# A change to a kernel

A Trainium2 kernel in Tile for eight cores. Each change is traced through the code before it is run; then its result is given, and at the end why.

## The inputs

From the reference program:

~~~python
kernel_name = 'mk_adaln_d1_jaxref_r8_ef8d47'
~~~

The reference program's inputs, by name, type and shape, before any split over the cores:

~~~text
L0_attn_x: bfloat16 [16, 256, 128]
L0_attn_inW_f: bfloat16 [512, 128]
L0_attn_convW_f: bfloat16 [256, 1, 4]
L0_attn_convB_f: bfloat16 [256]
L0_attn_xpW_f: bfloat16 [40, 256]
L0_attn_dtW_f: bfloat16 [256, 8]
L0_attn_dtB_f: bfloat16 [256]
L0_attn_Alog_f: bfloat16 [256, 16]
L0_attn_Dp_f: bfloat16 [256]
L0_attn_outW_f: bfloat16 [128, 256]
L0_attn_inW_b: bfloat16 [512, 128]
L0_attn_convW_b: bfloat16 [256, 1, 4]
L0_attn_convB_b: bfloat16 [256]
L0_attn_xpW_b: bfloat16 [40, 256]
L0_attn_dtW_b: bfloat16 [256, 8]
L0_attn_dtB_b: bfloat16 [256]
L0_attn_Alog_b: bfloat16 [256, 16]
L0_attn_Dp_b: bfloat16 [256]
L0_attn_outW_b: bfloat16 [128, 256]
L0_ffn_router_w: bfloat16 [8, 128]
L0_ffn_w1: bfloat16 [8, 128, 256]
L0_ffn_w2: bfloat16 [8, 256, 128]
L0_c: bfloat16 [16, 128]
L0_wmod: bfloat16 [128, 768]
~~~

## The kernel

This version passes the check below.

~~~python
from concourse import mybir
import concourse.bass as bass
AF = mybir.ActivationFunctionType
ALU = mybir.AluOpType
BF = mybir.dt.bfloat16
F32 = mybir.dt.float32
U32 = mybir.dt.uint32
def input_shard_spec():
    ax = ("core_a", "core_b", "hbm")
    return {"L0_attn_x": (ax, None, None), "L0_c": (ax, None)}
def kernel(tc, ins, outs):
    nc = tc.nc
    I = {k[3:]: v for k, v in ins.items()}
    out = outs[0]
    S = ("f", "b")
    W = lambda name, s: I[f"attn_{name}_{s}"]
    with tc.sbuf_pool(name="const", bufs=1) as cp, \
            tc.sbuf_pool(name="work", bufs=1) as wp, \
            tc.tile_pool(name="scratch", bufs=1, space=bass.MemoryType.DRAM) as dp, \
            tc.tile_pool(name="psum", bufs=2, space=bass.MemoryType.PSUM) as pp:
        def big(name):
            return pp.tile([128, 1024], F32, name=name, tag="big")
        def acc(name):
            return pp.tile([128, 512], F32, name=name, tag="acc")
        def misc(name):
            return pp.tile([128, 512], F32, name=name, tag="misc")
        def k1(shape, dt, name):
            return wp.tile(shape, dt, name=name, tag="k1", bufs=14)
        with tc.manual_schedule():
            body(nc, tc, I, S, W, out, cp, wp, dp, big, acc, misc, k1)
def body(nc, tc, I, S, W, out, cp, wp, dp, big, acc, misc, k1):
    crow = cp.tile([2, 128], BF, name="crow")
    rowsA = cp.tile([4, 128], BF, name="rowsA")
    rowsB = cp.tile([8, 128], BF, name="rowsB")
    x_sb = cp.tile([128, 4, 128], BF, name="x_sb")
    cw = cp.tile([128, 4, 4], BF, name="cw")
    wmod = cp.tile([128, 768], BF, name="wmod")
    al = cp.tile([128, 4, 16], BF, name="al")
    w1 = cp.tile([128, 8, 256], BF, name="w1")
    w2 = cp.tile([128, 16, 128], BF, name="w2")
    rw = cp.tile([8, 128], BF, name="rw")
    inw, xpn, dtn, own = {}, {}, {}, {}
    for s in S:
        inw[s] = k1([128, 4, 128], BF, f"inw_{s}")
        xpn[s] = cp.tile([40, 256], BF, name=f"xpn_{s}")
        dtn[s] = cp.tile([128, 2, 8], BF, name=f"dtn_{s}")
        own[s] = cp.tile([128, 256], BF, name=f"own_{s}")
    def ld_cw(eng, i):
        eng.dma_start(out=cw[:, 2 * i:2 * i + 2, :],
                      in_=W("convW", S[i])[:, :, :].rearrange("(c p) o k -> p c (o k)", p=128))
    def ld_row(eng, t, r, ap):
        eng.dma_start(out=t[r:r + 2, :], in_=ap.rearrange("(c p) -> c p", c=2))
    def ld_inw(s):
        nc.sync.dma_start(out=inw[s][:], in_=W("inW", s)[:, :].rearrange("(c p) d -> p c d", p=128))
    def ld_small(i):
        s = S[i]
        nc.sync.dma_start(out=xpn[s][:], in_=W("xpW", s)[:, :])
        nc.sync.dma_start(out=dtn[s][:], in_=W("dtW", s)[:, :].rearrange("(c p) r -> p c r", p=128))
        nc.sync.dma_start(out=al[:, 2 * i:2 * i + 2, :], in_=W("Alog", s)[:, :].rearrange("(c p) n -> p c n", p=128))
    nc.sync.dma_start(out=x_sb[:].rearrange("p (b j) d -> p b (j d)", b=2),
                      in_=I["attn_x"][:, :, :].rearrange("b (p j) d -> p b (j d)", j=2))
    nc.sync.dma_start(out=crow[:], in_=I["c"][:, :])
    ld_cw(nc.sync, 0)
    ld_inw("f")
    nc.sync.dma_start(out=wmod[:], in_=I["wmod"][:, :])
    ld_small(0)
    ld_inw("b")
    ld_cw(nc.sync, 1)
    ld_small(1)
    for r, (nm, s) in enumerate((("convB", "b"), ("dtB", "b"), ("Dp", "f"), ("Dp", "b"))):
        ld_row(nc.sync, rowsB, 2 * r, W(nm, s)[:])
    for s in S:
        nc.sync.dma_start(out=own[s][:], in_=W("outW", s)[:, :])
    nc.sync.dma_start(out=rw[:], in_=I["ffn_router_w"][:, :])
    ones = cp.tile([128, 128], F32, name="ones")
    nc.vector.memset(ones[:], 1.0)
    ident = cp.tile([128, 128], BF, name="ident")
    identf = cp.tile([128, 128], F32, name="identf")
    for t in (ident, identf):
        nc.gpsimd.affine_select(t[:], ones[:], pattern=[[1, 128]], compare_op=ALU.is_equal,
                                fill=0.0, base=0, channel_multiplier=-1)
    ld_row(nc.gpsimd, rowsA, 0, W("convB", "f")[:])
    ld_row(nc.gpsimd, rowsA, 2, W("dtB", "f")[:])
    warm = cp.tile([128, 512], BF, name="warm")
    nc.vector.memset(warm[:], 0.0)
    hpad = cp.tile([128, 2, 262], BF, name="hpad")
    nc.vector.memset(hpad[:, :, 0:3], 0.0)
    nc.vector.memset(hpad[:, :, 259:262], 0.0)
    nhalf = cp.tile([128, 4], F32, name="nhalf")
    nc.vector.memset(nhalf[:], -0.5)
    xpT, dtT = {}, {}
    for s in S:
        xpT[s] = cp.tile([128, 2, 48], BF, name=f"xpT_{s}")
        dtT[s] = cp.tile([8, 256], BF, name=f"dtT_{s}")
        nc.vector.memset(xpT[s][:, :, 24:32], 0.0)
    pw = big("ps_warm")
    def warmup(n, w=512):
        for _ in range(n):
            nc.tensor.matmul(pw[:, 0:w], lhsT=warm[:, 0:128], rhs=warm[:, 0:w], start=True, stop=True)
    warmup(5)
    diagc = {0: None, 1: None}
    for i in range(2):
        diagc[i] = wp.tile([128, 2, 4, 128], BF, name=f"diagc{i}", tag="k2", bufs=2)
    def mk_diagc(i, cs):
        for c in cs:
            nc.gpsimd.affine_select(diagc[i][:, c, :, :], cw[:, 2 * i + c, :].unsqueeze(2).to_broadcast([128, 4, 128]),
                                    pattern=[[0, 4], [1, 128]], compare_op=ALU.is_equal,
                                    fill=0.0, base=0, channel_multiplier=-1)
    csil = cp.tile([128, 2], F32, name="csil")
    ps = misc("ps_c")
    nc.tensor.matmul(ps[:, 0:2], lhsT=crow[:], rhs=ident[0:2, 0:2], start=True, stop=True)
    nc.scalar.activation(csil[:], ps[:, 0:2], AF.Silu)
    mk_diagc(0, (0,))
    st = wp.tile([128, 4, 6], F32, name="st")
    mv = wp.tile([128, 4, 2], F32, name="mv")
    ve = wp.tile([128, 4], F32, name="ve")
    rstd = wp.tile([128, 4], F32, name="rstd")
    for b in range(2):
        for j in (2 * b, 2 * b + 1):
            nc.vector.bn_stats(st[:, j, :], x_sb[:, j, :])
        for j in (2 * b, 2 * b + 1):
            nc.vector.bn_aggr(mv[:, j, :], st[:, j, :])
        nc.vector.tensor_scalar_add(ve[:, 2 * b:2 * b + 2], mv[:, 2 * b:2 * b + 2, 1], 1e-5)
        nc.gpsimd.tensor_tensor(rstd[:, 2 * b:2 * b + 2], ve[:, 2 * b:2 * b + 2], nhalf[:, 0:2], ALU.pow)
        if b == 0:
            mk_diagc(0, (1,))
    mk_diagc(1, (0, 1))
    cs3 = cp.tile([128, 3, 2], BF, name="cs3")
    cr = wp.tile([128, 2, 2], F32, name="cr")
    nc.vector.tensor_copy(cs3[:, 0, :], csil[:])
    nc.vector.tensor_sub(cr[:, 0, :], csil[:], cs3[:, 0, :])
    nc.vector.tensor_copy(cs3[:, 1, :], cr[:, 0, :])
    nc.vector.tensor_sub(cr[:, 1, :], cr[:, 0, :], cs3[:, 1, :])
    nc.vector.tensor_copy(cs3[:, 2, :], cr[:, 1, :])
    psm = big("ps_mod")
    mod = cp.tile([128, 12], F32, name="mod")
    sc1 = cp.tile([128, 4], F32, name="sc1")
    sa = lambda b: mod[:, b:b + 1]
    sb = lambda b: mod[:, 6 + b:7 + b]
    def mod_mm(js):
        for j in js:
            for k in range(3):
                nc.tensor.matmul(psm[:, 2 * j:2 * j + 2], lhsT=wmod[:, 128 * j:128 * j + 128], rhs=cs3[:, k, :],
                                 start=(k == 0), stop=(k == 2))
    cxw, zw = {}, {}
    for s in S:
        cxw[s] = cp.tile([128, 2, 4, 128], BF, name=f"cxw_{s}")
        zw[s] = cp.tile([128, 256], BF, name=f"zw_{s}")
    def prep_conv(i, c, eng):
        s = S[i]
        ps = acc("ps_cx")
        nc.tensor.matmul(ps[:], lhsT=inw[s][:, c, :], rhs=diagc[i][:, c, :, :].rearrange("p k e -> p (k e)"),
                         start=True, stop=True)
        eng(cxw[s][:, c, :, :].rearrange("p k e -> p (k e)"), ps[:])
    def prep_z(s, eng, pool):
        ps = pool("ps_zw")
        for c in range(2):
            nc.tensor.matmul(ps[:, 128 * c:128 * c + 128], lhsT=inw[s][:, 2 + c, :], rhs=ident[:],
                             start=True, stop=True)
        eng(zw[s][:], ps[:, 0:256])
    def prep_small(i, eng, pool):
        s = S[i]
        ps = pool("ps_xp")
        for c in range(2):
            nc.tensor.matmul(ps[:, 40 * c:40 * c + 40], lhsT=xpn[s][:, 128 * c:128 * c + 128],
                             rhs=ident[0:40, 0:40], start=True, stop=True)
        for c in range(2):
            nc.tensor.matmul(ps[0:8, 128 + 128 * c:256 + 128 * c], lhsT=dtn[s][:, c, :], rhs=ident[:],
                             start=True, stop=True)
        pv = ps[:, 0:80].rearrange("p (c e) -> p c e", c=2)
        eng(xpT[s][:, :, 0:24], pv[:, :, 0:24])
        eng(xpT[s][:, :, 32:48], pv[:, :, 24:40])
        eng(dtT[s][:], ps[0:8, 128:384])
    xh = wp.tile([128, 4, 128], BF, name="xh")
    def ln_x(b):
        for j in range(2):
            q = 2 * b + j
            nc.vector.tensor_scalar(xh[:, q, :], x_sb[:, q, :], mv[:, q, 0:1], rstd[:, q:q + 1],
                                    ALU.subtract, ALU.mult)
    def ln_T(b, ps):
        for j in range(2):
            nc.tensor.matmul(ps[:, 128 * j:128 * j + 128], lhsT=xh[:, 2 * b + j, :], rhs=ident[:], start=True, stop=True)
    def ln_h(b, ps):
        nc.vector.tensor_scalar(hpad[:, b, 3:259].rearrange("p (t j) -> p j t", j=2),
                                ps[:, 0:256].rearrange("p (j t) -> p j t", j=2),
                                sc1[:, b:b + 1], sa(b), ALU.mult, ALU.add)
    vecA = cp.tile([128, 4], F32, name="vecA")
    vecB = cp.tile([128, 8], F32, name="vecB")
    convB = lambda i, c: vecA[:, c:c + 1] if i == 0 else vecB[:, c:c + 1]
    dtB = lambda i, c: vecA[:, 2 + c:3 + c] if i == 0 else vecB[:, 2 + c:3 + c]
    Dp = lambda i, c: vecB[:, 4 + 2 * i + c:5 + 2 * i + c]
    warmup(1)
    prep_conv(0, 0, nc.scalar.copy)
    ln_x(0)
    ps0 = misc("ps_xT")
    ln_T(0, ps0)
    mod_mm((0, 1))
    nc.vector.tensor_scalar_add(sc1[:, 0:2], psm[:, 2:4], 1.0)
    nc.vector.tensor_copy(mod[:, 0:2], psm[:, 0:2])
    ln_h(0, ps0)
    prep_conv(0, 1, nc.scalar.copy)
    ps = acc("ps_rowsA")
    nc.tensor.matmul(ps[:, 0:4], lhsT=rowsA[:], rhs=ident[0:4, 0:4], start=True, stop=True)
    nc.scalar.copy(vecA[:], ps[:, 0:4])
    ln_x(1)
    ps1 = misc("ps_xT")
    ln_T(1, ps1)
    ln_h(1, ps1)
    u, sz, delta, duT, dtt, dB, cbc, ct, Bt = {}, {}, {}, {}, {}, {}, {}, {}, {}
    for s in S:
        for c in range(2):
            u[s, c] = cp.tile([128, 512], BF, name=f"u_{s}{c}")
            delta[s, c] = cp.tile([128, 512], F32, name=f"delta_{s}{c}")
            sz[s, c] = cp.tile([128, 512], BF, name=f"sz_{s}{c}")
        dtt[s] = cp.tile([8, 512], BF, name=f"dtt_{s}")
        ct[s] = cp.tile([48, 512], BF, name=f"ct_{s}")
        Bt[s] = cp.tile([128, 4, 16], BF, name=f"Bt_{s}")
    def bsl(bs):
        return slice(256 * bs[0], 256 * bs[-1] + 256)
    def u_mm(i, c, bs, ps):
        s = S[i]
        for n, b in enumerate(bs):
            for k in range(4):
                o = k if s == "f" else 6 - k
                nc.tensor.matmul(ps[:, 256 * n:256 * n + 256], lhsT=cxw[s][:, c, k, :], rhs=hpad[:, b, o:o + 256],
                                 start=(k == 0), stop=(k == 3))
    def u_silu(i, c, bs, ps):
        nc.scalar.activation(u[S[i], c][:, bsl(bs)], ps[:, 0:256 * len(bs)], AF.Silu, bias=convB(i, c))
    def z_mm(s, c, ps):
        nc.tensor.matmul(ps[:], lhsT=zw[s][:, 128 * c:128 * c + 128], rhs=hpad[:, :, 3:259], start=True, stop=True)
    def z_silu(s, c, ps):
        nc.scalar.activation(sz[s, c][:], ps[:], AF.Silu)
    def dc_mm(s, bs, ps):
        for c in range(2):
            nc.tensor.matmul(ps[0:48, 0:256 * len(bs)], lhsT=xpT[s][:, c, :], rhs=u[s, c][:, bsl(bs)],
                             start=(c == 0), stop=(c == 1))
    def dtt_cp(s, bs, ps, eng):
        eng(dtt[s][:, bsl(bs)], ps[0:8, 0:256 * len(bs)])
    def ct_cp(s, bs, ps):
        nc.vector.tensor_copy(ct[s][32:48, bsl(bs)], ps[32:48, 0:256 * len(bs)])
    def c_bcast(s, b, split):
        cd = dp.tile([16, 256], BF, name=f"cd_{s}{b}")
        nc.sync.dma_start(out=cd[:], in_=ct[s][32:48, 256 * b:256 * b + 256])
        cbc[s, b] = cp.tile([128, 16, 256], BF, name=f"cbc_{s}{b}", tag="cbc", bufs=3)
        n = 16 // split
        for g in range(split):
            nc.sync.dma_start(out=cbc[s, b][:, n * g:n * g + n, :],
                              in_=cd[n * g:n * g + n, :].unsqueeze(0).to_broadcast([128, n, 256]))
    def B_mm(s, bs, ps):
        for b in bs:
            for k in range(2):
                q = 2 * b + k
                for c in range(2):
                    nc.tensor.matmul(ps[:, 16 * q:16 * q + 16], lhsT=u[s, c][:, 128 * q:128 * q + 128],
                                     rhs=xpT[s][:, c, 8:24], start=(c == 0), stop=(c == 1))
    def B_cp(s, bs, ps):
        q = slice(2 * bs[0], 2 * bs[-1] + 2)
        nc.vector.tensor_copy(Bt[s][:, q, :].rearrange("p a n -> p (a n)"), ps[:, 16 * q.start:16 * q.stop])
    def B_diag(s, b, split):
        for k in range(2):
            dB[s, 2 * b + k] = cp.tile([128, 16, 128], BF, name=f"dB_{s}{2 * b + k}", tag="dB", bufs=6)
        n = 16 // split
        for g in range(split):
            for k in range(2):
                nc.gpsimd.affine_select(dB[s, 2 * b + k][:, n * g:n * g + n, :],
                                        Bt[s][:, 2 * b + k, n * g:n * g + n].unsqueeze(2).to_broadcast([128, n, 128]),
                                        pattern=[[0, n], [1, 128]], compare_op=ALU.is_equal,
                                        fill=0.0, base=0, channel_multiplier=-1)
    def dt_mm(s, c, bs, ps):
        nc.tensor.matmul(ps[:, 0:256 * len(bs)], lhsT=dtT[s][:, 128 * c:128 * c + 128], rhs=dtt[s][:, bsl(bs)],
                         start=True, stop=True)
    def sp_act(i, c, bs, ps):
        nc.scalar.activation(delta[S[i], c][:, bsl(bs)], ps[:, 0:256 * len(bs)], AF.Softplus, bias=dtB(i, c))
    def du_mul(s, b):
        r = []
        for c in range(2):
            d = wp.tile([128, 256], BF, name=f"du{c}", tag=f"du{c}", bufs=2)
            nc.vector.tensor_mul(d[:], delta[s, c][:, 256 * b:256 * b + 256], u[s, c][:, 256 * b:256 * b + 256])
            r.append(d)
        return r
    def du_T(s, b, du, eng, ps):
        duT[s, b] = cp.tile([128, 2, 256], BF, name=f"duT_{s}{b}")
        for c in range(2):
            for k in range(2):
                nc.tensor.matmul(ps[:, 256 * k + 128 * c:256 * k + 128 * c + 128],
                                 lhsT=du[c][:, 128 * k:128 * k + 128], rhs=ident[:], start=True, stop=True)
        eng(duT[s, b][:].rearrange("p a d -> p (a d)"), ps[:])
    A = cp.tile([128, 4, 16], F32, name="A")
    def mk_A(i):
        ea = wp.tile([128, 32], F32, name=f"ea{i}")
        nc.scalar.activation(ea[:], al[:, 2 * i:2 * i + 2, :].rearrange("p a n -> p (a n)"), AF.Exp)
        nc.scalar.activation(A[:, 2 * i:2 * i + 2, :].rearrange("p a n -> p (a n)"), ea[:], AF.Copy, scale=-1.0)
    vcopy = nc.vector.tensor_copy
    for b in range(2):
        for c in range(2):
            ps = acc("ps_u")
            u_mm(0, c, (b,), ps)
            u_silu(0, c, (b,), ps)
        if b == 0:
            prep_small(0, vcopy, misc)
            prep_z("f", vcopy, misc)
    psr = misc("ps_rowsB")
    nc.tensor.matmul(psr[:, 0:8], lhsT=rowsB[:], rhs=ident[0:8, 0:8], start=True, stop=True)
    vcopy(vecB[:], psr[:, 0:8])
    psd0 = misc("ps_dc")
    dc_mm("f", (0,), psd0)
    dtt_cp("f", (0,), psd0, vcopy)
    for c in range(2):
        ps = acc("ps_z")
        z_mm("f", c, ps)
        z_silu("f", c, ps)
    psb = misc("ps_B")
    B_mm("f", (0,), psb)
    B_cp("f", (0,), psb)
    B_diag("f", 0, 4)
    ct_cp("f", (0,), psd0)
    c_bcast("f", 0, 4)
    psd1 = misc("ps_dc")
    dc_mm("f", (1,), psd1)
    dtt_cp("f", (1,), psd1, vcopy)
    spd = [acc("ps_dt"), acc("ps_dt")]
    for b in range(2):
        for c in range(2):
            nc.tensor.matmul(spd[c][:, 256 * b:256 * b + 256], lhsT=dtT["f"][:, 128 * c:128 * c + 128],
                             rhs=dtt["f"][:, 256 * b:256 * b + 256], start=True, stop=True)
            nc.scalar.activation(delta["f", c][:, 256 * b:256 * b + 256], spd[c][:, 256 * b:256 * b + 256],
                                 AF.Softplus, bias=dtB(0, c))
    mod_mm((2, 3, 4, 5))
    vcopy(mod[:, 2:12], psm[:, 2:12])
    psb = misc("ps_B")
    B_mm("f", (1,), psb)
    B_cp("f", (1,), psb)
    ct_cp("f", (1,), psd1)
    c_bcast("f", 1, 1)
    nc.sync.dma_start(out=w1[:], in_=I["ffn_w1"][:, :, :].rearrange("e d f -> d e f"))
    nc.sync.dma_start(out=w2[:], in_=I["ffn_w2"][:, :, :].rearrange("e (c p) d -> p (e c) d", p=128))
    mk_A(0)
    psc = big("ps_cxb")
    for c in range(2):
        nc.tensor.matmul(psc[:, 512 * c:512 * c + 512], lhsT=inw["b"][:, c, :],
                         rhs=diagc[1][:, c, :, :].rearrange("p k e -> p (k e)"), start=True, stop=True)
    vcopy(cxw["b"][:, 0, :, :].rearrange("p k e -> p (k e)"), psc[:, 0:512])
    du = du_mul("f", 0)
    du_T("f", 0, du, vcopy, misc("ps_duT"))
    groups = [(i, c, g) for i in range(2) for c in range(2) for g in range(4)]
    SEQ = [(0, 0), (1, 0), (0, 1), (2, 0), (1, 1), (3, 0), (2, 1), (4, 0), (3, 1), (5, 0), (6, 0), (4, 1), (7, 0)]
    SEQ += [(q, 0) for q in range(8, 16)] + [(q, 1) for q in (5, 6, 7)] + [(q, 1) for q in range(8, 16)]
    ON_DVE = {1, 4, 10, 11, 16, 17, 20, 22, 31}
    NOW = {20, 31}
    dA, pbs, hs, hcs, yps, yg = {}, {}, {}, {}, {}, {}
    dgD = cp.tile([128, 4, 128], BF, name="dgD")
    halves = []
    def exps(q, bs, ks=range(4)):
        i, c, g = groups[q]
        s = S[i]
        if (q, bs[0]) not in dA:
            if len(bs) == 2:
                t = wp.tile([128, 2, 4, 256], F32, name="dA", tag="dA", bufs=6)
            else:
                if not halves:
                    p = wp.tile([128, 2, 4, 256], F32, name="dA", tag="dA", bufs=6)
                    halves.extend([p[:, 0:1, :, :], p[:, 1:2, :, :]])
                t = halves.pop(0)
            rc = 0 if s == "f" else 255
            nc.vector.memset(t[:, :, :, rc:rc + 1], 0.0)
            for n, b in enumerate(bs):
                dA[q, b] = t[:, n, :, :]
            dA["t", q, bs[0]] = t
        t = dA["t", q, bs[0]]
        lo = 1 if s == "f" else 0
        src = delta[s, c][:].rearrange("p (b t) -> p b t", b=2)
        for k in ks:
            nc.scalar.activation(t[:, :, k, lo:lo + 255], src[:, bs[0]:bs[-1] + 1, lo:lo + 255], AF.Exp,
                                 scale=A[:, 2 * i + c, 4 * g + k:4 * g + k + 1])
    def dbu(k):
        q, b = SEQ[k]
        i, c, g = groups[q]
        s = S[i]
        pb = big("ps_dbu")
        pbs[k] = pb
        pv = pb[:].rearrange("p (n t) -> p n t", n=4)
        for h in range(2):
            for k_ in range(2):
                nc.tensor.matmul(pv[:, 2 * h:2 * h + 2, 128 * k_:128 * k_ + 128],
                                 lhsT=duT[s, b][:, k_, 128 * c:128 * c + 128],
                                 rhs=dB[s, 2 * b + k_][:, 4 * g + 2 * h:4 * g + 2 * h + 2, :], start=True, stop=True)
    def scan(k):
        q, b = SEQ[k]
        s = S[groups[q][0]]
        pb = pbs[k]
        h_ = wp.tile([128, 1024], BF, name="h_", tag="h_", bufs=3)
        hs[k] = h_
        a_ = dA[q, b].rearrange("p n t -> p (n t)")
        nsp = 4 if k in (0, 13) else 1
        for m in range(nsp):
            sl = slice(1024 // nsp * m, 1024 // nsp * (m + 1))
            if s == "f":
                nc.vector.tensor_tensor_scan(h_[:, sl], a_[:, sl], pb[:, sl], 0.0, ALU.mult, ALU.add)
            else:
                nc.vector.tensor_tensor_scan(h_[:, sl][:, ::-1], a_[:, sl][:, ::-1], pb[:, sl][:, ::-1], 0.0,
                                             ALU.mult, ALU.add)
    def hc(k):
        q, b = SEQ[k]
        i, c, g = groups[q]
        hcs[k] = wp.tile([128, 1024], BF, name="hc", tag="hc", bufs=4)
        eng = nc.vector if k in ON_DVE else nc.gpsimd
        eng.tensor_mul(hcs[k][:], hs[k][:], cbc[S[i], b][:, 4 * g:4 * g + 4, :].rearrange("p n t -> p (n t)"))
    def ysum(k):
        q, b = SEQ[k]
        i, c, g = groups[q]
        if g == 0:
            yps[b] = acc("ps_y")
            nc.tensor.matmul(yps[b][:, 0:256], lhsT=dgD[:, 2 * i + c, :], rhs=u[S[i], c][:, 256 * b:256 * b + 256],
                             start=True, stop=False)
        nc.tensor.matmul(yps[b][:, 0:256], lhsT=ident[:], rhs=warm[:, 0:256], start=False, stop=False)
        for m in range(4):
            nc.tensor.matmul(yps[b][:, 0:256], lhsT=ident[:], rhs=hcs[k][:, 256 * m:256 * m + 256],
                             start=False, stop=(g == 3 and m == 3))
    def ygate(k):
        q, b = SEQ[k]
        i, c, g = groups[q]
        if g == 3:
            yg[b, i, c] = wp.tile([128, 256], BF, name=f"yg{b}{i}{c}")
            nc.vector.tensor_mul(yg[b, i, c][:], yps[b][:, 0:256], sz[S[i], c][:, 256 * b:256 * b + 256])
    exps(0, (0,))
    exps(1, (0,))
    dbu(0)
    B_diag("f", 1, 1)
    nc.gpsimd.affine_select(dgD[:], vecB[:, 4:8].unsqueeze(2).to_broadcast([128, 4, 128]),
                            pattern=[[0, 4], [1, 128]], compare_op=ALU.is_equal,
                            fill=0.0, base=0, channel_multiplier=-1)
    exps(0, (1,))
    exps(2, (0, 1))
    gates = cp.tile([128, 4], F32, name="gates")
    hga = cp.tile([128, 2], F32, name="hga")
    dga = cp.tile([128, 2, 128], BF, name="dga")
    owT = cp.tile([128, 2, 2, 2, 128], BF, name="owT")
    gbb = cp.tile([128, 2, 128], F32, name="gbb")
    rT = cp.tile([128, 8], F32, name="rT")
    iota8 = cp.tile([128, 8], F32, name="iota8")
    def bg_gates():
        P = nc.gpsimd
        P.tensor_scalar(sc1[:, 2:4], mod[:, 8:10], 1.0, None, ALU.add)
        gt = wp.tile([128, 3, 4], F32, name="gt")
        for i, col in enumerate((4, 10)):
            g = mod[:, col:col + 2]
            sl = slice(2 * i, 2 * i + 2)
            P.tensor_scalar(gt[:, 0, sl], g, 0.0, 2.0, ALU.is_ge, ALU.mult)
            P.tensor_scalar(gt[:, 0, sl], gt[:, 0, sl], -1.0, None, ALU.add)
            P.tensor_tensor(gt[:, 1, sl], g, gt[:, 0, sl], ALU.mult)
            P.tensor_scalar(gt[:, 1, sl], gt[:, 1, sl], 0.25, None, ALU.max)
            P.tensor_tensor(gates[:, sl], gt[:, 1, sl], gt[:, 0, sl], ALU.mult)
        P.tensor_scalar(hga[:], gates[:, 0:2], 0.5, None, ALU.mult)
        P.affine_select(dga[:], hga[:].unsqueeze(2).to_broadcast([128, 2, 128]),
                        pattern=[[0, 2], [1, 128]], compare_op=ALU.is_equal,
                        fill=0.0, base=0, channel_multiplier=-1)
        P.iota(iota8[:], pattern=[[1, 8]], base=0, channel_multiplier=0, allow_small_or_imprecise_dtypes=True)
    def bg_ow(i):
        ps = misc("ps_ow")
        for c in range(2):
            nc.tensor.matmul(ps[:, 256 * c:256 * c + 256], lhsT=own[S[i]][:, 128 * c:128 * c + 128],
                             rhs=dga[:].rearrange("p b o -> p (b o)"), start=True, stop=True)
        nc.scalar.copy(owT[:, :, i, :, :].rearrange("p b c o -> p c b o"),
                       ps[:].rearrange("p (c b o) -> p c b o", c=2, b=2))
    def bg_gb():
        dg = wp.tile([128, 2, 128], F32, name="dg")
        for b in range(2):
            nc.scalar.activation(dg[:, b, :], identf[:], AF.Copy, scale=gates[:, 2 + b:3 + b])
        ps = misc("ps_gb")
        nc.tensor.matmul(ps[:, 0:256], lhsT=ones[:], rhs=dg[:].rearrange("p b o -> p (b o)"), start=True, stop=True)
        nc.tensor.matmul(ps[:, 256:264], lhsT=rw[:], rhs=ident[0:8, 0:8], start=True, stop=True)
        nc.scalar.copy(gbb[:].rearrange("p b o -> p (b o)"), ps[:, 0:256])
        nc.scalar.copy(rT[:], ps[:, 256:264])
    T = {0: {}, 1: {}}
    def t_x1(b):
        t = T[b]
        ps = misc("ps_o")
        for j in range(2):
            n = 0
            for i in range(2):
                for c in range(2):
                    nc.tensor.matmul(ps[:, 128 * j:128 * j + 128],
                                     lhsT=yg[b, i, c][:].rearrange("p (t j) -> p j t", j=2)[:, j, :],
                                     rhs=owT[:, b, i, c, :], start=(n == 0), stop=(n == 3))
                    n += 1
        x1 = t["x1"] = k1([128, 2, 128], F32, f"x1_{b}")
        st2 = wp.tile([128, 2, 6], F32, name=f"st2_{b}")
        mv2 = wp.tile([128, 2, 2], F32, name=f"mv2_{b}")
        ve2 = wp.tile([128, 2], F32, name=f"ve2_{b}")
        rs2 = wp.tile([128, 2], F32, name=f"rs2_{b}")
        nc.vector.tensor_add(x1[:].rearrange("p j d -> p (j d)"), ps[:, 0:256],
                             x_sb[:, 2 * b:2 * b + 2, :].rearrange("p j d -> p (j d)"))
        for j in range(2):
            nc.vector.bn_stats(st2[:, j, :], x1[:, j, :])
        for j in range(2):
            nc.vector.bn_aggr(mv2[:, j, :], st2[:, j, :])
        nc.vector.tensor_scalar_add(ve2[:], mv2[:, :, 1], 1e-5)
        nc.gpsimd.tensor_tensor(rs2[:], ve2[:], nhalf[:, 0:2], ALU.pow)
        t["mv2"], t["rs2"] = mv2, rs2
        if b == 0:
            t_xh2(b)
    def t_xh2(b):
        t = T[b]
        xh2 = t["xh2"] = k1([128, 2, 128], F32, f"xh2_{b}")
        for j in range(2):
            (nc.gpsimd if b == 0 else nc.vector).tensor_scalar(
                xh2[:, j, :], t["x1"][:, j, :], t["mv2"][:, j, 0:1], t["rs2"][:, j:j + 1], ALU.subtract, ALU.mult)
    def t_h2(b):
        t = T[b]
        ps = [misc("ps_hT"), misc("ps_hT")]
        for j in range(2):
            nc.tensor.transpose(ps[j][:, 0:128], t["xh2"][:, j, :], identf[:])
        h2f = t["h2f"] = k1([128, 256], F32, f"h2f_{b}")
        h2 = t["h2"] = wp.tile([128, 256], BF, name=f"h2_{b}")
        def h2a(o, j):
            nc.scalar.activation(o[:, 128 * j:128 * j + 128], ps[j][:, 0:128], AF.Identity,
                                 scale=sc1[:, 2 + b:3 + b], bias=sb(b))
        def h2v(o, j):
            nc.vector.tensor_scalar(o[:, 128 * j:128 * j + 128], ps[j][:, 0:128], sc1[:, 2 + b:3 + b], sb(b),
                                    ALU.mult, ALU.add)
        if b == 0:
            for o in (h2, h2f):
                for j in range(2):
                    h2a(o, j)
        else:
            h2v(h2, 0)
            h2a(h2, 1)
            h2a(h2f, 0)
            h2v(h2f, 1)
        t["gl"] = {}
        t["oe"] = wp.tile([128, 4, 2, 2, 128], BF, name=f"oe_{b}", tag="oe", bufs=1)
    def t_router(b):
        t = T[b]
        ps = misc("ps_r")
        for j in range(2):
            nc.tensor.matmul(ps[:, 8 * j:8 * j + 8], lhsT=t["h2f"][:, 128 * j:128 * j + 128], rhs=rT[:],
                             start=True, stop=True)
        lg = t["lg"] = wp.tile([128, 2, 8], F32, name=f"lg_{b}")
        (nc.scalar.copy if b == 0 else vcopy)(lg[:].rearrange("p j e -> p (j e)"), ps[:, 0:16])
    def t_e1(b, e):
        t = T[b]
        ps = (misc, acc)[e % 2 if b == 1 else 0]("ps_e1")
        for c in range(2):
            nc.tensor.matmul(ps[:, 256 * c:256 * c + 256], lhsT=w1[:, e, 128 * c:128 * c + 128], rhs=t["h2"][:],
                             start=True, stop=True)
        gl = t["gl"][e] = k1([128, 2, 256], BF, "gl")
        nc.scalar.activation(gl[:].rearrange("p c t -> p (c t)"), ps[:], AF.Gelu)
    def t_top(b):
        t = T[b]
        lg = t["lg"]
        mx = wp.tile([128, 2, 8], F32, name=f"mx_{b}")
        ix = wp.tile([128, 2, 8], U32, name=f"ix_{b}")
        ixf = t["ixf"] = wp.tile([128, 2, 2], F32, name=f"ixf_{b}")
        dd = wp.tile([128, 2], F32, name=f"dd_{b}")
        th = t["th"] = wp.tile([128, 2], F32, name=f"th_{b}")
        for j in range(2):
            nc.vector.max(mx[:, j, :], lg[:, j, :])
        nc.vector.tensor_sub(dd[:], mx[:, :, 0], mx[:, :, 1])
        nc.scalar.activation(th[:], dd[:], AF.Tanh, scale=0.5)
        for j in range(2):
            nc.vector.max_index(ix[:, j, :], mx[:, j, :], lg[:, j, :])
        nc.vector.tensor_copy(ixf[:], ix[:, :, 0:2])
    def t_we(b):
        t = T[b]
        ww = wp.tile([128, 2, 2], F32, name=f"ww_{b}")
        nc.vector.tensor_scalar(ww[:, 0, :], t["th"][:], 0.5, 0.5, ALU.mult, ALU.add)
        nc.vector.tensor_scalar(ww[:, 1, :], t["th"][:], -0.5, 0.5, ALU.mult, ALU.add)
        wf = wp.tile([128, 2, 2, 8], F32, name=f"wf_{b}")
        for j in range(2):
            for k in range(2):
                nc.vector.tensor_scalar(wf[:, k, j, :], iota8[:], t["ixf"][:, j, k:k + 1], ww[:, k, j:j + 1],
                                        ALU.is_equal, ALU.mult)
        we = t["we"] = wp.tile([128, 2, 8], F32, name=f"we_{b}")
        nc.vector.tensor_add(we[:], wf[:, 0, :, :], wf[:, 1, :, :])
    def t_e2(b, p):
        t = T[b]
        ps = misc("ps_e2") if b == 0 else big("ps_e2")
        for j in range(2):
            for e in (2 * p, 2 * p + 1):
                o = 256 * j + 128 * (e % 2)
                for c in range(2):
                    nc.tensor.matmul(ps[:, o:o + 128], lhsT=t["gl"][e][:, c, 128 * j:128 * j + 128],
                                     rhs=w2[:, 2 * e + c, :], start=(c == 0), stop=(c == 1))
        if b == 0:
            for j in range(2):
                for e in range(2):
                    nc.scalar.activation(t["oe"][:, p, j, e, :], ps[:, 256 * j + 128 * e:256 * j + 128 * e + 128],
                                         AF.Copy, scale=t["we"][:, j, 2 * p + e:2 * p + e + 1])
        else:
            nc.vector.tensor_mul(t["oe"][:, p, :, :, :],
                                 ps[:, 0:512].rearrange("p (j e d) -> p j e d", j=2, e=2),
                                 t["we"][:, :, 2 * p:2 * p + 2].unsqueeze(3).to_broadcast([128, 2, 2, 128]))
    def t_sum(b, p):
        t = T[b]
        if p == 0:
            t["ps_f"] = (misc if b == 0 else acc)("ps_f")
        for e in range(2):
            nc.tensor.matmul(t["ps_f"][:, 0:256], lhsT=ident[:], rhs=t["oe"][:, p, :, e, :],
                             start=(p == 0 and e == 0), stop=(p == 3 and e == 1))
    def t_out(b):
        t = T[b]
        ft = k1([128, 2, 128], F32, f"ft_{b}")
        nc.vector.tensor_mul(ft[:], t["ps_f"][:, 0:256].rearrange("p (j d) -> p j d", j=2),
                             gbb[:, b, :].unsqueeze(1).to_broadcast([128, 2, 128]))
        mine = wp.tile([128, 256], BF, name=f"mine_{b}")
        nc.vector.tensor_add(mine[:], ft[:].rearrange("p j d -> p (j d)"), t["x1"][:].rearrange("p j d -> p (j d)"))
        every = wp.tile([128, 8, 256], BF, name=f"every{b}")
        with tc.collective(replica_groups=[list(range(8))], shared_outs=[every[:]], sems=1) as cc:
            (recv,) = cc.sems
            cc.remote_dma_broadcast_einops(every[:], mine[:], remote_sem=recv, repeat="R p f -> S p R f")
            cc.wait_inc(recv, 16, acquire=[every[:]])
        nc.sync.dma_start(out=out[:, :, :].rearrange("(r b) (p j) d -> b p r (j d)", b=2, j=2)[b], in_=every[:])
    keep = {}
    tailE = [(q, (0,)) for q in range(9, 16)] + [(q, (1,)) for q in (5, 6, 7)] + [(q, (1,)) for q in range(8, 16)]
    def nextE():
        exps(*tailE.pop(0))
    def slot_pe(k):
        if k == 0:
            vcopy(cxw["b"][:, 1, :, :].rearrange("p k e -> p (k e)"), psc[:, 512:1024])
            exps(1, (1,))
            d = du_mul("f", 1)
            du_T("f", 1, d, vcopy, misc("ps_duT"))
        elif k == 1:
            exps(3, (0, 1))
        elif k == 2:
            exps(4, (0, 1))
            prep_z("b", nc.scalar.copy, misc)
            prep_small(1, nc.scalar.copy, misc)
        elif k == 3:
            mk_A(1)
        elif k == 4:
            exps(5, (0,))
            keep["u0"] = misc("ps_u")
            u_mm(1, 0, (0, 1), keep["u0"])
        elif k == 5:
            keep["u1"] = misc("ps_u")
            u_mm(1, 1, (0, 1), keep["u1"])
        elif k == 7:
            for c in range(2):
                u_silu(1, c, (0, 1), keep[f"u{c}"])
            for c in range(2):
                ps = misc("ps_z")
                z_mm("b", c, ps)
                z_silu("b", c, ps)
            exps(6, (0,))
        elif k == 9:
            keep["dc"] = misc("ps_dc")
            dc_mm("b", (0, 1), keep["dc"])
            dtt_cp("b", (0, 1), keep["dc"], nc.scalar.copy)
            psb = misc("ps_B")
            B_mm("b", (0, 1), psb)
            B_cp("b", (0, 1), psb)
            ct_cp("b", (0, 1), keep["dc"])
            c_bcast("b", 0, 1)
            exps(7, (0,))
            B_diag("b", 0, 1)
        elif k == 10:
            for c in range(2):
                ps = misc("ps_dt")
                dt_mm("b", c, (0, 1), ps)
                sp_act(1, c, (0, 1), ps)
        elif k == 11:
            keep["du"] = du_mul("b", 0)
            exps(8, (0,), range(0, 2))
        elif k == 12:
            nextE(), nextE(), nextE(), nextE()
        elif k == 14:
            keep["du"] = du_mul("b", 1)
        elif k == 15:
            du_T("b", 1, keep["du"], nc.scalar.copy, misc("ps_duT"))
            B_diag("b", 1, 1)
            c_bcast("b", 1, 1)
        elif k == 16:
            bg_ow(0)
        elif k == 17:
            bg_ow(1)
        elif k == 18:
            bg_gb()
        elif k == 22:
            t_x1(0)
        elif k == 25:
            t_h2(0)
        elif k == 26:
            t_router(0)
        elif k == 27:
            for e in range(2):
                t_e1(0, e)
            t_top(0)
            for e in range(2, 4):
                t_e1(0, e)
        elif k == 28:
            t_we(0)
            for e in range(4, 8):
                t_e1(0, e)
        elif k == 29:
            t_e2(0, 0)
            t_e2(0, 1)
        elif k == 30:
            t_e2(0, 2)
            t_e2(0, 3)
        if 13 <= k <= 26 and tailE:
            nextE()
    last = len(SEQ) - 1
    for k in range(len(SEQ)):
        if k < last and k != 12:
            dbu(k + 1)
        if k >= 2 and k - 2 not in NOW:
            ysum(k - 2)
        if k - 1 in NOW:
            ysum(k - 1)
        if k == 12:
            du_T("b", 0, keep["du"], nc.scalar.copy, misc("ps_duT"))
            exps(8, (0,), range(2, 4))
            dbu(13)
        scan(k)
        if k in NOW or k not in ON_DVE:
            hc(k)
        if k >= 1 and k - 1 in ON_DVE and k - 1 not in NOW:
            hc(k - 1)
        for m in (k - 2, k - 1):
            if m >= 0 and ((m in NOW) == (m == k - 1)):
                ygate(m)
        if k == 3:
            bg_gates()
        slot_pe(k)
    ysum(last - 1)
    ysum(last)
    ygate(last)
    t_x1(1)
    for p in range(4):
        t_sum(0, p)
    t_out(0)
    t_xh2(1)
    t_h2(1)
    t_e1(1, 0)
    t_router(1)
    t_e1(1, 1)
    t_top(1)
    for e in range(2, 8):
        t_e1(1, e)
    t_we(1)
    t_e2(1, 0)
    t_e2(1, 1)
    t_sum(1, 0)
    t_e2(1, 2)
    t_sum(1, 1)
    t_e2(1, 3)
    t_sum(1, 2)
    t_sum(1, 3)
    t_out(1)
~~~

## The check

Each version is built for the chip and then run in the instruction-level simulator with its race detector on. The run must end, and the outputs must be finite and agree with the reference within bounds. A version can fail by a data race, a semaphore race, a deadlock, NaN or inf, wrong values, a read of memory that it has not written, or a refusal by the build. The simulator fills memory that was never written with NaN and refuses most reads of bytes that still belong to an earlier tile. Tile gives a tile its slot at its first write; tiles of one tag take their slots in the order in which the code first writes them, while other ready work may be reordered; a deadlock over slots is found when the kernel is built.

## Change 1, to the kernel above

~~~diff
--- before.py
+++ after.py
@@ -94,6 +94,7 @@
         dtT[s] = cp.tile([8, 256], BF, name=f"dtT_{s}")
         nc.vector.memset(xpT[s][:, :, 24:32], 0.0)
     pw = big("ps_warm")
+    psm = pw[:, 512:536]
     def warmup(n, w=512):
         for _ in range(n):
             nc.tensor.matmul(pw[:, 0:w], lhsT=warm[:, 0:128], rhs=warm[:, 0:w], start=True, stop=True)
@@ -110,29 +111,46 @@
     ps = misc("ps_c")
     nc.tensor.matmul(ps[:, 0:2], lhsT=crow[:], rhs=ident[0:2, 0:2], start=True, stop=True)
     nc.scalar.activation(csil[:], ps[:, 0:2], AF.Silu)
+    cwf = cp.tile([128, 4], F32, name="cwf")
     mk_diagc(0, (0,))
     st = wp.tile([128, 4, 6], F32, name="st")
     mv = wp.tile([128, 4, 2], F32, name="mv")
     ve = wp.tile([128, 4], F32, name="ve")
     rstd = wp.tile([128, 4], F32, name="rstd")
-    for b in range(2):
-        for j in (2 * b, 2 * b + 1):
-            nc.vector.bn_stats(st[:, j, :], x_sb[:, j, :])
-        for j in (2 * b, 2 * b + 1):
-            nc.vector.bn_aggr(mv[:, j, :], st[:, j, :])
-        nc.vector.tensor_scalar_add(ve[:, 2 * b:2 * b + 2], mv[:, 2 * b:2 * b + 2, 1], 1e-5)
-        nc.gpsimd.tensor_tensor(rstd[:, 2 * b:2 * b + 2], ve[:, 2 * b:2 * b + 2], nhalf[:, 0:2], ALU.pow)
-        if b == 0:
-            mk_diagc(0, (1,))
-    mk_diagc(1, (0, 1))
     cs3 = cp.tile([128, 3, 2], BF, name="cs3")
     cr = wp.tile([128, 2, 2], F32, name="cr")
+    xh = wp.tile([128, 4, 128], BF, name="xh")
+    def stat(j):
+        nc.vector.bn_stats(st[:, j, :], x_sb[:, j, :])
+    def aggr(j):
+        nc.vector.bn_aggr(mv[:, j, :], st[:, j, :])
+    def rstd_b(b):
+        sl = slice(2 * b, 2 * b + 2)
+        nc.vector.tensor_scalar_add(ve[:, sl], mv[:, sl, 1], 1e-5)
+        nc.gpsimd.tensor_tensor(rstd[:, sl], ve[:, sl], nhalf[:, 0:2], ALU.pow)
+    def ln_x(q):
+        nc.vector.tensor_scalar(xh[:, q, :], x_sb[:, q, :], mv[:, q, 0:1], rstd[:, q:q + 1], ALU.subtract, ALU.mult)
+    stat(0)
+    stat(1)
+    aggr(0)
+    nc.vector.tensor_copy(cwf[:], cw[:, 1, :])
+    for k in range(4):
+        nc.scalar.activation(diagc[0][:, 1, k, :], ident[:], AF.Copy, scale=cwf[:, k:k + 1])
+    aggr(1)
     nc.vector.tensor_copy(cs3[:, 0, :], csil[:])
+    rstd_b(0)
     nc.vector.tensor_sub(cr[:, 0, :], csil[:], cs3[:, 0, :])
+    stat(2)
     nc.vector.tensor_copy(cs3[:, 1, :], cr[:, 0, :])
+    stat(3)
     nc.vector.tensor_sub(cr[:, 1, :], cr[:, 0, :], cs3[:, 1, :])
+    aggr(2)
     nc.vector.tensor_copy(cs3[:, 2, :], cr[:, 1, :])
-    psm = big("ps_mod")
+    ln_x(0)
+    ln_x(1)
+    aggr(3)
+    rstd_b(1)
+    mk_diagc(1, (0, 1))
     mod = cp.tile([128, 12], F32, name="mod")
     sc1 = cp.tile([128, 4], F32, name="sc1")
     sa = lambda b: mod[:, b:b + 1]
@@ -171,12 +189,6 @@
         eng(xpT[s][:, :, 0:24], pv[:, :, 0:24])
         eng(xpT[s][:, :, 32:48], pv[:, :, 24:40])
         eng(dtT[s][:], ps[0:8, 128:384])
-    xh = wp.tile([128, 4, 128], BF, name="xh")
-    def ln_x(b):
-        for j in range(2):
-            q = 2 * b + j
-            nc.vector.tensor_scalar(xh[:, q, :], x_sb[:, q, :], mv[:, q, 0:1], rstd[:, q:q + 1],
-                                    ALU.subtract, ALU.mult)
     def ln_T(b, ps):
         for j in range(2):
             nc.tensor.matmul(ps[:, 128 * j:128 * j + 128], lhsT=xh[:, 2 * b + j, :], rhs=ident[:], start=True, stop=True)
@@ -189,23 +201,22 @@
     convB = lambda i, c: vecA[:, c:c + 1] if i == 0 else vecB[:, c:c + 1]
     dtB = lambda i, c: vecA[:, 2 + c:3 + c] if i == 0 else vecB[:, 2 + c:3 + c]
     Dp = lambda i, c: vecB[:, 4 + 2 * i + c:5 + 2 * i + c]
+    warmup(2)
+    prep_conv(0, 0, nc.scalar.copy)
     warmup(1)
-    prep_conv(0, 0, nc.scalar.copy)
-    ln_x(0)
+    mod_mm((0, 1))
     ps0 = misc("ps_xT")
     ln_T(0, ps0)
-    mod_mm((0, 1))
     nc.vector.tensor_scalar_add(sc1[:, 0:2], psm[:, 2:4], 1.0)
     nc.vector.tensor_copy(mod[:, 0:2], psm[:, 0:2])
     ln_h(0, ps0)
     prep_conv(0, 1, nc.scalar.copy)
-    ps = acc("ps_rowsA")
-    nc.tensor.matmul(ps[:, 0:4], lhsT=rowsA[:], rhs=ident[0:4, 0:4], start=True, stop=True)
-    nc.scalar.copy(vecA[:], ps[:, 0:4])
-    ln_x(1)
-    ps1 = misc("ps_xT")
-    ln_T(1, ps1)
-    ln_h(1, ps1)
+    psr = misc("ps_rowsA")
+    nc.tensor.matmul(psr[:, 0:4], lhsT=rowsA[:], rhs=ident[0:4, 0:4], start=True, stop=True)
+    nc.scalar.copy(vecA[:], psr[:, 0:4])
+    warmup(1, 256)
+    ln_x(2)
+    ln_x(3)
     u, sz, delta, duT, dtt, dB, cbc, ct, Bt = {}, {}, {}, {}, {}, {}, {}, {}, {}
     for s in S:
         for c in range(2):
@@ -291,14 +302,20 @@
         nc.scalar.activation(ea[:], al[:, 2 * i:2 * i + 2, :].rearrange("p a n -> p (a n)"), AF.Exp)
         nc.scalar.activation(A[:, 2 * i:2 * i + 2, :].rearrange("p a n -> p (a n)"), ea[:], AF.Copy, scale=-1.0)
     vcopy = nc.vector.tensor_copy
-    for b in range(2):
-        for c in range(2):
-            ps = acc("ps_u")
-            u_mm(0, c, (b,), ps)
-            u_silu(0, c, (b,), ps)
-        if b == 0:
-            prep_small(0, vcopy, misc)
-            prep_z("f", vcopy, misc)
+    psu = big("ps_u")
+    for c in range(2):
+        u_mm(0, c, (0,), psu[:, 512 * c:512 * c + 512])
+        u_silu(0, c, (0,), psu[:, 512 * c:512 * c + 512])
+        if c == 0:
+            ps1 = misc("ps_xT")
+            ln_T(1, ps1)
+            ln_h(1, ps1)
+    prep_small(0, vcopy, misc)
+    prep_z("f", vcopy, misc)
+    for c in range(2):
+        ps = acc("ps_u")
+        u_mm(0, c, (1,), ps)
+        u_silu(0, c, (1,), ps)
     psr = misc("ps_rowsB")
     nc.tensor.matmul(psr[:, 0:8], lhsT=rowsB[:], rhs=ident[0:8, 0:8], start=True, stop=True)
     vcopy(vecB[:], psr[:, 0:8])
@@ -315,6 +332,10 @@
     B_diag("f", 0, 4)
     ct_cp("f", (0,), psd0)
     c_bcast("f", 0, 4)
+    psc = big("ps_cxb")
+    for c in range(2):
+        nc.tensor.matmul(psc[:, 512 * c:512 * c + 512], lhsT=inw["b"][:, c, :],
+                         rhs=diagc[1][:, c, :, :].rearrange("p k e -> p (k e)"), start=True, stop=True)
     psd1 = misc("ps_dc")
     dc_mm("f", (1,), psd1)
     dtt_cp("f", (1,), psd1, vcopy)
@@ -327,6 +348,8 @@
                                  AF.Softplus, bias=dtB(0, c))
     mod_mm((2, 3, 4, 5))
     vcopy(mod[:, 2:12], psm[:, 2:12])
+    for c in range(2):
+        vcopy(cxw["b"][:, c, :, :].rearrange("p k e -> p (k e)"), psc[:, 512 * c:512 * c + 512])
     psb = misc("ps_B")
     B_mm("f", (1,), psb)
     B_cp("f", (1,), psb)
@@ -335,17 +358,14 @@
     nc.sync.dma_start(out=w1[:], in_=I["ffn_w1"][:, :, :].rearrange("e d f -> d e f"))
     nc.sync.dma_start(out=w2[:], in_=I["ffn_w2"][:, :, :].rearrange("e (c p) d -> p (e c) d", p=128))
     mk_A(0)
-    psc = big("ps_cxb")
-    for c in range(2):
-        nc.tensor.matmul(psc[:, 512 * c:512 * c + 512], lhsT=inw["b"][:, c, :],
-                         rhs=diagc[1][:, c, :, :].rearrange("p k e -> p (k e)"), start=True, stop=True)
-    vcopy(cxw["b"][:, 0, :, :].rearrange("p k e -> p (k e)"), psc[:, 0:512])
+    warmup(3)
     du = du_mul("f", 0)
     du_T("f", 0, du, vcopy, misc("ps_duT"))
+    du = du_mul("f", 1)
     groups = [(i, c, g) for i in range(2) for c in range(2) for g in range(4)]
     SEQ = [(0, 0), (1, 0), (0, 1), (2, 0), (1, 1), (3, 0), (2, 1), (4, 0), (3, 1), (5, 0), (6, 0), (4, 1), (7, 0)]
     SEQ += [(q, 0) for q in range(8, 16)] + [(q, 1) for q in (5, 6, 7)] + [(q, 1) for q in range(8, 16)]
-    ON_DVE = {1, 4, 10, 11, 16, 17, 20, 22, 31}
+    ON_DVE = {1, 10, 16, 20, 31}
     NOW = {20, 31}
     dA, pbs, hs, hcs, yps, yg = {}, {}, {}, {}, {}, {}
     dgD = cp.tile([128, 4, 128], BF, name="dgD")
@@ -472,24 +492,21 @@
         nc.scalar.copy(gbb[:].rearrange("p b o -> p (b o)"), ps[:, 0:256])
         nc.scalar.copy(rT[:], ps[:, 256:264])
     T = {0: {}, 1: {}}
-    def t_x1(b):
-        t = T[b]
-        ps = misc("ps_o")
-        for j in range(2):
-            n = 0
-            for i in range(2):
-                for c in range(2):
-                    nc.tensor.matmul(ps[:, 128 * j:128 * j + 128],
-                                     lhsT=yg[b, i, c][:].rearrange("p (t j) -> p j t", j=2)[:, j, :],
-                                     rhs=owT[:, b, i, c, :], start=(n == 0), stop=(n == 3))
-                    n += 1
+    units = [(i, c) for i in range(2) for c in range(2)]
+    def t_o(b, units, ps):
+        for j in range(2):
+            for i, c in units:
+                nc.tensor.matmul(ps[j][:, 0:128], lhsT=yg[b, i, c][:].rearrange("p (t j) -> p j t", j=2)[:, j, :],
+                                 rhs=owT[:, b, i, c, :], start=((i, c) == (0, 0)), stop=((i, c) == (1, 1)))
+    def t_x1(b, ps):
+        t = T[b]
         x1 = t["x1"] = k1([128, 2, 128], F32, f"x1_{b}")
         st2 = wp.tile([128, 2, 6], F32, name=f"st2_{b}")
         mv2 = wp.tile([128, 2, 2], F32, name=f"mv2_{b}")
         ve2 = wp.tile([128, 2], F32, name=f"ve2_{b}")
         rs2 = wp.tile([128, 2], F32, name=f"rs2_{b}")
-        nc.vector.tensor_add(x1[:].rearrange("p j d -> p (j d)"), ps[:, 0:256],
-                             x_sb[:, 2 * b:2 * b + 2, :].rearrange("p j d -> p (j d)"))
+        for j in range(2):
+            nc.vector.tensor_add(x1[:, j, :], ps[j][:, 0:128], x_sb[:, 2 * b + j, :])
         for j in range(2):
             nc.vector.bn_stats(st2[:, j, :], x1[:, j, :])
         for j in range(2):
@@ -597,6 +614,10 @@
         for e in range(2):
             nc.tensor.matmul(t["ps_f"][:, 0:256], lhsT=ident[:], rhs=t["oe"][:, p, :, e, :],
                              start=(p == 0 and e == 0), stop=(p == 3 and e == 1))
+    def tail_warm():
+        pz = big("ps_warm")
+        for _ in range(6):
+            nc.tensor.matmul(pz[:, 0:512], lhsT=warm[:, 0:128], rhs=warm[:], start=True, stop=True)
     def t_out(b):
         t = T[b]
         ft = k1([128, 2, 128], F32, f"ft_{b}")
@@ -616,10 +637,9 @@
         exps(*tailE.pop(0))
     def slot_pe(k):
         if k == 0:
-            vcopy(cxw["b"][:, 1, :, :].rearrange("p k e -> p (k e)"), psc[:, 512:1024])
             exps(1, (1,))
-            d = du_mul("f", 1)
-            du_T("f", 1, d, vcopy, misc("ps_duT"))
+            du_T("f", 1, du, vcopy, misc("ps_duT"))
+            bg_gates()
         elif k == 1:
             exps(3, (0, 1))
         elif k == 2:
@@ -635,7 +655,7 @@
         elif k == 5:
             keep["u1"] = misc("ps_u")
             u_mm(1, 1, (0, 1), keep["u1"])
-        elif k == 7:
+        elif k == 6:
             for c in range(2):
                 u_silu(1, c, (0, 1), keep[f"u{c}"])
             for c in range(2):
@@ -643,13 +663,14 @@
                 z_mm("b", c, ps)
                 z_silu("b", c, ps)
             exps(6, (0,))
-        elif k == 9:
+        elif k == 8:
             keep["dc"] = misc("ps_dc")
             dc_mm("b", (0, 1), keep["dc"])
             dtt_cp("b", (0, 1), keep["dc"], nc.scalar.copy)
-            psb = misc("ps_B")
-            B_mm("b", (0, 1), psb)
-            B_cp("b", (0, 1), psb)
+            keep["B"] = misc("ps_B")
+            B_mm("b", (0, 1), keep["B"])
+        elif k == 9:
+            B_cp("b", (0, 1), keep["B"])
             ct_cp("b", (0, 1), keep["dc"])
             c_bcast("b", 0, 1)
             exps(7, (0,))
@@ -677,28 +698,36 @@
         elif k == 18:
             bg_gb()
         elif k == 22:
-            t_x1(0)
+            pso = [misc("ps_o"), misc("ps_o")]
+            t_o(0, units, pso)
+            t_x1(0, pso)
+        elif k == 24:
+            t_h2(0)
         elif k == 25:
-            t_h2(0)
+            t_router(0)
         elif k == 26:
-            t_router(0)
+            t_top(0)
+            t_e1(0, 0)
+            t_e1(0, 1)
         elif k == 27:
-            for e in range(2):
-                t_e1(0, e)
-            t_top(0)
-            for e in range(2, 4):
-                t_e1(0, e)
+            t_we(0)
+            t_e1(0, 2)
+            t_e1(0, 3)
         elif k == 28:
-            t_we(0)
-            for e in range(4, 8):
-                t_e1(0, e)
+            t_e1(0, 4)
+            t_e1(0, 5)
         elif k == 29:
+            t_e1(0, 6)
+            t_e1(0, 7)
+        elif k == 30:
             t_e2(0, 0)
             t_e2(0, 1)
-        elif k == 30:
+        elif k == 31:
             t_e2(0, 2)
             t_e2(0, 3)
-        if 13 <= k <= 26 and tailE:
+        if 13 <= k and tailE and k != 26:
+            nextE()
+        if 17 <= k <= 20:
             nextE()
     last = len(SEQ) - 1
     for k in range(len(SEQ)):
@@ -720,16 +749,18 @@
         for m in (k - 2, k - 1):
             if m >= 0 and ((m in NOW) == (m == k - 1)):
                 ygate(m)
-        if k == 3:
-            bg_gates()
         slot_pe(k)
+    pso = [misc("ps_o"), misc("ps_o")]
+    t_o(1, units[:3], pso)
     ysum(last - 1)
     ysum(last)
     ygate(last)
-    t_x1(1)
+    t_o(1, units[3:], pso)
+    t_x1(1, pso)
     for p in range(4):
         t_sum(0, p)
     t_out(0)
+    tail_warm()
     t_xh2(1)
     t_h2(1)
     t_e1(1, 0)
~~~

### Trace

1. Hunks in order.
- `psm = pw[:, 512:536]`: the modulation sums move into the second bank of `ps_warm`; the separate `ps_mod` tile of tag `big` goes.
- New `cwf` [128,4] F32; `diagc[0][:,1]` is built by four ScalarE copies; the LN statistics are split into `stat`, `aggr`, `rstd_b` and `ln_x(q)`.
- Warm-ups move, `rowsA` goes to tag `misc`, and `psu` takes tag `big`.
- `psc` is filled earlier and both halves are copied at once; `warmup(3)` follows; `du` for b=1 is made earlier.
- `ON_DVE` shrinks; `t_o` splits out of `t_x1` with two `misc` tiles; `tail_warm` is added on `big`.
- `bg_gates` moves to k=0, other slots shift, and `nextE` runs twice for k=17..20.

2. PSUM size. `big` is 4096 bytes, two banks, times 2 slots; `acc` and `misc` are one bank times 2 each: 4+2+2=8 banks, unchanged.

3. Does sharing `pw` corrupt the modulation? `warmup` writes `pw[:, 0:w]`, w at most 512, which is bank 0. `psm` is columns 512 to 535, bank 1. The Trainium skill's PSUM page says a first matmul clears bits over its own 2 KiB bank only, and only bits. `mod_mm` closes each j's three matmuls before the next j starts, and columns 2:4 keep their data until `vcopy(mod[:, 2:12], psm[:, 2:12])`. Indices reach 12 of 24 columns. Closed.

4. Slots of `big`. First writes run `pw`, `psu`, `psc`, `ps_dbu`. `pw` stays live through `mod_mm((2, 3, 4, 5))` and `warmup(3)`, both after `psc` on TensorE. Is there a deadlock? `psu` ends with `u_silu(0, 1, (0,), ...)`, issued before `psc`, so one slot comes free without any later instruction. Slots are taken from a free pool, so `psc` takes that one. Strict rotation would give it `pw`'s slot and hang, but allocation is described as from the free pool. `dbu(0)` gets `psc`'s slot after the two copies, or `pw`'s after `warmup(3)`; both precede it. Closed with that reservation.

5. Diagonal and LN. `nc.vector.tensor_copy(cwf[:], cw[:, 1, :])` takes index 2*0+1, the slice `mk_diagc(0,(1,))` used. Each `activation(..., AF.Copy, scale=cwf[:, k:k + 1])` multiplies `ident` by the per-partition tap, giving the same diagonal. `aggr(0)` and `aggr(1)` precede `rstd_b(0)`; `aggr(2)` and `aggr(3)` precede `rstd_b(1)`. `ln_x(0)`, `ln_x(1)` precede `ln_T(0, ps0)`; `ln_x(2)`, `ln_x(3)` precede `ln_T(1, ps1)`. ScalarE's order, Silu then four copies, waits on the `cw` load and statistics already queued. The added SBUF is 16 bytes per partition before padding.

6. `psu`. `u_mm(0, c, (0,), psu[:, 512 * c:512 * c + 512])` uses 256 columns in a bank of its own per c, and reads `hpad[:, 0, ...]`, written by `ln_h(0)` and the pad memsets. `vecA` is copied before `u_silu`. `ln_h(1)` precedes the b=1 `u_mm`. `rowsA` in `misc` shares with `ps0`, two tiles for two slots, both read at once.

7. `du`. `slot_pe` assigns no local `du`, so `du_T("f", 1, du, ...)` sees the outer pair from `du_mul("f", 1)`. Tags `du0`/`du1` have 2 slots; both b's fit, and `delta["f"]` for b=1 is already written by the Softplus loop. Closed.

8. Does exponentiating ahead overrun `dA` (6 slots, memset on VectorE ahead of later scans)? `tailE` has 18 entries: 4 at k=12, 4 over k=13..16, 8 over k=17..20, 1 each at 21 and 22. No pop from an empty list. Halves pair: the tile opened at k=17 holds (6,1),(7,1); k=18 opens (8,1),(9,1); k=19 (10,1),(11,1); k=20 (12,1),(13,1); k=21 (14,1),(15,1). At k=20, after scan 20, live tiles are {(15,0),(5,1)} plus the three from k=17..19: four, and the new one makes five. At k=21 scan 21 frees the first, and four plus one is five again. At k=12 it is three or fewer. The sixth slot is never exceeded. Moving `exps(6,(0,))` to k=6 uses the half opened at k=4.

9. `hc` and `ysum`. With 11 on GpSimd, k=11 writes `hc(11)` then `hc(10)`; `ysum(10)` comes at k=12 and `ysum(9)` has already been issued at k=11, so live products stay within 4. `h_` at scan k needs one of its three slots free, and `hc(k-3)` is always issued earlier. NOW entries 20 and 31 are unchanged.

10. `misc` across slots. k=4 and k=5 hold `u0`, `u1`, both drained at k=6 before `ps_z`. k=8 holds `dc` and `B`, drained by ScalarE and VectorE at k=8 and 9; nothing else takes `misc` between. `bg_gates` at k=0 reads `mod[:, 4:12]`, copied before the loop, and writes `dga` before `bg_ow(0)` at k=16.

11. `t_o`. `yg[0,1,1]` comes from index 20, gated at k=21, before k=22. For b=1, `units[:3]` need indices 23 and 27, gated by k=29. Sums for j=0 and j=1 are interleaved and left open: would one start clear the other's bits? `pso` is two `misc` tiles, hence two banks, so no. Between the parts only `acc` is used (`ysum`), and `t_sum(0, 0)` takes `misc` after `t_x1(1, pso)` has read both.

12. Batch-0 tail. `t_h2` at 24, router 25, `t_top` 26, `t_we` 27, `t_e1` through 29, `t_e2` at 30 and 31: each reader follows its writer. Tag `k1`: x1, xh2, h2f and eight gl are 11 of 14, the `inw` pair long free. `tail_warm` writes a `big` tile that nothing reads; all `ps_dbu` are consumed by scans issued earlier, and `ps_e2` for b=1 comes after.

13. Weighing. No fault follows from the printed lines. The riskiest new access is `psc`'s first write while `pw` is still live; the early `u_silu` on `psu` closes it. A slot deadlock is the main remaining risk; a pass is expected.

Verdict before the run: it passes the check (chance of passing: 82 in 100).

### Result

The version passed the check.

## Why change 1 passed

A near version read memory that it had not written, or went out of bounds:

~~~text
concourse.bass_interp.WorkerFailure: Worker process crashed during simulation: 1 (exit code 1), 2 (exit code 1), 3 (exit code 1), 4 (exit code 1), 5 (exit code 1), 6 (exit code 1), 7 (exit code 1), 8 (exit code 1)
Worker 1 raised RuntimeError: Attempt to read data for sbuf tensor cwf_178 (id: 37) accessed memory that's uninitialized
(The other workers' errors are in this exception's `raised`, and on stderr.)
~~~

From that version to this one:

~~~diff
--- before.py
+++ after.py
@@ -114,6 +114,4 @@
     cwf = cp.tile([128, 4], F32, name="cwf")
     mk_diagc(0, (0,))
-    for k in range(4):
-        nc.scalar.activation(diagc[0][:, 1, k, :], ident[:], AF.Copy, scale=cwf[:, k:k + 1])
     st = wp.tile([128, 4, 6], F32, name="st")
     mv = wp.tile([128, 4, 2], F32, name="mv")
@@ -137,4 +135,6 @@
     aggr(0)
     nc.vector.tensor_copy(cwf[:], cw[:, 1, :])
+    for k in range(4):
+        nc.scalar.activation(diagc[0][:, 1, k, :], ident[:], AF.Copy, scale=cwf[:, k:k + 1])
     aggr(1)
     nc.vector.tensor_copy(cs3[:, 0, :], csil[:])
~~~

The easiest place to break is the new tile `cwf`. VectorE writes it in `nc.vector.tensor_copy(cwf[:], cw[:, 1, :])`, and ScalarE reads it in `nc.scalar.activation(diagc[0][:, 1, k, :], ident[:], AF.Copy, scale=cwf[:, k:k + 1])`.

The passing version writes the copy first and the four activations after it, so Tile sees a read after a write and makes ScalarE wait. In the near version the same four activations stood right after `mk_diagc(0, (0,))`, before any line had written `cwf`. Tile takes dependencies from the accesses already traced, so there was no earlier write to wait for. The message fits: "sbuf tensor cwf_178 … accessed memory that's uninitialized". Moving the loop below the copy is the whole difference between the two versions.

The deciding rule is that a read is ordered only behind writes that the code places before it. It comes from the code's order and Tile's tracking, and the message confirms it.

The second delicate place is the two slots of `big`. `psc` is first written while `pw` is still needed by `mod_mm((2, 3, 4, 5))`. The last `u_silu` on `psu` is issued earlier, so that slot can come free. The build completed, so no slot deadlock was found there.

On a chip. No chip run of this version is shown, and a pass in the simulator leaves that open.

The trace in hindsight. Right outcome. Step 5 bears on the deciding place: it quotes the `cwf` copy and the activation, but argues that the values agree and never states that the write stands before the read, which is what the near version's failure turns on.

Step 11 is incomplete in "`units[:3]` need indices 23 and 27": the three units (0,0), (0,1), (1,0) of batch 1 need SEQ indices 8, 23 and 27. All are gated by k=29, so its conclusion stands.

Recounted and sound: 8 banks, 18 tail entries (4+4+8+1+1), at most five `dA` tiles at k=20 and k=21, 11 of 14 `k1` slots.

The result settles step 4's reservation: `psc` did not have to take `pw`'s slot.

To carry over. When a change adds a small staging tile written by one engine and read by another in Tile, check that the write is traced above every read; a read placed higher gets no wait and meets unwritten memory.
